# A change to a kernel

A Trainium2 kernel in raw Bass. Each change is traced through the code before it is run; then its result is given, and at the end why.

## The inputs

The reference program's inputs, by name, type and shape:

~~~text
x: float32 [2, 128, 2048]
ctx_4096: float32 [2, 2048, 2048]
L0_xattn_x1_scale: float32 [1]
L0_xattn_x1_zp: float32 [1]
L0_xattn_x2_scale: float32 [1]
L0_xattn_x2_zp: float32 [1]
L0_attn_weight: float32 [2048, 2048]
L0_attn_mask: int32 [2048, 2048]
L0_ffn_gate_t: int32 [7168, 2048]
L0_ffn_up_t: int32 [7168, 2048]
L0_ffn_down_t: int32 [2048, 7168]
L0_ffn_gate_s: float32 [7168]
L0_ffn_up_s: float32 [7168]
L0_ffn_down_s: float32 [2048]
~~~

## The kernel

This version passes the check below.

~~~python
from contextlib import ExitStack
import concourse.bass as bass
from concourse import mybir
P = 128
D = 2048
B = 2
KT = D // P
FF = 7168
FT = FF // P
BANK = 512
NB = D // BANK
BLK = 32
NBLK = D // BLK
RAW = 8
CONV = 4
EPS = 1e-5
ROUND = 2.0 ** 23
QMAX = 255.0
XSCALE = 2.0 ** 10
ALU = mybir.AluOpType
ACT = mybir.ActivationFunctionType
F32 = mybir.dt.float32
F32R = mybir.dt.float32r
F16 = mybir.dt.float16
I32 = mybir.dt.int32
U8 = mybir.dt.uint8
AXX = mybir.AxisListType.X
CTX_TILES = B * KT
ATT_TILES = 2 * KT
GU_TILES = 2 * FT
EARLY = 4
LATE = 1
SPLIT = range(2, 15)
CHUNKS = FT // 4
DOWN_TILES = NB * CHUNKS
def perceiver_layer(nc, x, ctx, x1_scale, x1_zp, x2_scale, x2_zp, w_t, mask_t, gate, up, down,
                    gate_s, up_s, down_s, out):
    with ExitStack() as es:
        def sb(name, shape, dt):
            return es.enter_context(nc.sbuf_tensor(name, shape, dt))
        def sem(name):
            return es.enter_context(nc.semaphore(name))
        raw = sb("raw", [P, RAW, D], F32)
        conv = sb("conv", [P, CONV, D], F16)
        X = sb("X", [P, B, D], F32)
        L = sb("L", [P, B, D], F32)
        xt16 = sb("xt16", [P, KT * 2 * B * P], F16)
        q1t = xt16[:, :].rearrange("p (b k s r) -> p b k s r", b=B, k=KT, s=2)
        xnt = xt16[:, :].rearrange("p (k s r) -> p k s r", k=KT, s=2)
        xt32 = sb("xt32", [P, KT, B * P], F32)
        ident = sb("ident", [P, P], F32)
        gate_lo, up_lo, gate_sum, up_sum, silu, h32 = (xt32[:, 2 * n:2 * n + 2, :] for n in range(6))
        gs = sb("gs", [P, FT], F32)
        us = sb("us", [P, FT], F32)
        blk_tot = sb("blk_tot", [P, KT * 2], F32)
        blk_on_t = sb("blk_on_t", [P, 2, BLK], F32)
        blk_on = sb("blk_on", [P, NBLK], F32)
        stats = sb("stats", [P, B, NB * 6], F32)
        small = sb("small", [P, 48], F32)
        with ExitStack() as scope:
            q8 = scope.enter_context(nc.sbuf_tensor("q8", [P, CONV + B, D], U8))
            ctx8 = [q8[:, s, :] for s in range(CONV)]
            x8 = [q8[:, CONV + b, :] for b in range(B)]
        with ExitStack() as scope:
            w_hi, w_lo = (scope.enter_context(nc.sbuf_tensor(name, [P, 2, D], F32R)) for name in ("w_hi", "w_lo"))
            xt_hi, xt_lo = (scope.enter_context(nc.sbuf_tensor(name, [P, len(SPLIT), B * P], F32R))
                            for name in ("xt_hi", "xt_lo"))
        hid = sb("hid", [P, FT, 2, B * P], F16)
        def col(n):
            return small[:, n:n + 1]
        s1, z1, s2, z2, r1, r2, zc2, dz2, s12, cdz, gmax, umax, gall, uall, fscale, finv, epsc, tmpc = map(col, range(18))
        mean_var = [small[:, 20 + 2 * b:22 + 2 * b] for b in range(B)]
        std = [col(24 + b) for b in range(B)]
        rstd = [col(26 + b) for b in range(B)]
        newt = [col(28 + b) for b in range(B)]
        shift = col(32)
        rowsum = [col(30 + b) for b in range(B)]
        bank = [es.enter_context(nc.psum_tensor(f"bank{n}", [P, BANK], F32)) for n in range(8)]
        scalars_in = sem("scalars_in")
        x_in = [sem(f"x_in{b}") for b in range(B)]
        scales_in = sem("scales_in")
        down_s_in = sem("down_s_in")
        raw_in = [sem(f"raw_in{s}") for s in range(RAW)]
        out_done_early = sem("out_done_early")
        out_done_last = sem("out_done_last")
        ident_ready = sem("ident_ready")
        step = sem("step")
        const_ready = sem("const_ready")
        var_ready = sem("var_ready")
        std_ready = sem("std_ready")
        norm_ready = sem("norm_ready")
        act_norm_ready = sem("act_norm_ready")
        shift_ready = sem("shift_ready")
        q_affine = sem("q_affine")
        q_ready = sem("q_ready")
        transposed = sem("transposed")
        hi_ready = sem("hi_ready")
        lo_ready = sem("lo_ready")
        fp32_ready = sem("fp32_ready")
        ctx_quantised = sem("ctx_quantised")
        conv_ready = sem("conv_ready")
        early_ready = sem("early_ready")
        conv_used = sem("conv_used")
        sum_done = sem("sum_done")
        mask_read = sem("mask_read")
        mask_step = sem("mask_step")
        weight_ready = sem("weight_ready")
        w_hi_ready = sem("w_hi_ready")
        w_lo_ready = sem("w_lo_ready")
        x_hi_ready = sem("x_hi_ready")
        weight_used = sem("weight_used")
        max_ready = sem("max_ready")
        max_all = sem("max_all")
        scale_ready = sem("scale_ready")
        gate_done = sem("gate_done")
        up_done = sem("up_done")
        gate_lo_ready = sem("gate_lo_ready")
        up_lo_ready = sem("up_lo_ready")
        gate_sum_ready = sem("gate_sum_ready")
        up_sum_ready = sem("up_sum_ready")
        silu_ready = sem("silu_ready")
        prod_ready = sem("prod_ready")
        high_ready = sem("high_ready")
        hidden_ready = sem("hidden_ready")
        down_ready = sem("down_ready")
        down_used = sem("down_used")
        down_row0 = sem("down_row0")
        scaled_sum = sem("scaled_sum")
        out_ready = sem("out_ready")
        down_scale = L[:, 0, :]
        def q1t_at(b, j, h):
            return (bank[4 + j][:, :].rearrange("p (m r) -> p m r", m=4), q1t[:, b, 4 * j:4 * j + 4, h, :])
        def xnt_at(b, j, h):
            return (bank[4 * b + j][:, :].rearrange("p (m r) -> p m r", m=4),
                    xnt[:, 4 * j:4 * j + 4, h, b * P:(b + 1) * P])
        block = es.enter_context(nc.Block())
        @block.sync
        def _(sp):
            sp.dma_start(X[:, 0, :], x[0]).then_inc(x_in[0], 16)
            for dst, src in ((s1, x1_scale), (z1, x1_zp), (s2, x2_scale), (z2, x2_zp)):
                sp.dma_start(dst, src.partition_broadcast(P)).then_inc(scalars_in, 16)
            sp.dma_start(X[:, 1, :], x[1]).then_inc(x_in[1], 16)
            def ctx_round(i, first):
                for s in range(RAW):
                    if not first:
                        sp.wait_ge(ctx_quantised, (i - 1) * RAW + s + 1)
                    sp.dma_start(raw[:, s, :], ctx[i * RAW + s]).then_inc(raw_in[s], 16)
            ctx_round(0, True)
            with sp.Fori(1, CTX_TILES // RAW) as i:
                ctx_round(i, False)
            def load_mask(k, s):
                sp.dma_start(raw[:, s, :].bitcast(I32), mask_t[k]).then_inc(raw_in[s], 16)
            def load_weights(k, s):
                sp.dma_start(raw[:, s, :], w_t[k]).then_inc(raw_in[s], 16)
            def load_mask_again(k, s):
                sp.wait_ge(mask_read, k - 3)
                load_mask(k, s)
            def load_weights_again(k, s, first):
                sp.wait_ge(*((weight_used, k - 3) if first else (w_lo_ready, k * 2 - 2 * (3 + SPLIT.start))))
                load_weights(k, s)
            for load, k, s in ((load_mask, 0, 0), (load_mask, 1, 2), (load_weights, 0, 1), (load_mask, 2, 4),
                               (load_weights, 1, 3), (load_mask, 3, 6), (load_weights, 2, 5)):
                sp.wait_ge(ctx_quantised, CTX_TILES - RAW + s + 1)
                load(k, s)
            load_mask_again(4, 0)
            sp.wait_ge(ctx_quantised, CTX_TILES)
            load_weights(3, 7)
            for k in range(4, 8):
                load_mask_again(k + 1, 2 * ((k + 1) % 4))
                load_weights_again(k, 2 * (k % 4) + 1, k - 4 < SPLIT.start)
            with sp.Fori(2, KT // 4 - 1) as i:
                for m in range(4):
                    load_mask_again(i * 4 + (m + 1), 2 * ((m + 1) % 4))
                    load_weights_again(i * 4 + m, 2 * m + 1, False)
            for k in range(KT - 4, KT):
                if k + 1 < KT:
                    load_mask_again(k + 1, 2 * ((k + 1) % 4))
                load_weights_again(k, 2 * (k % 4) + 1, False)
            sp.dma_start(gs[:, :], gate_s).then_inc(scales_in, 16)
            sp.dma_start(us[:, :], up_s).then_inc(scales_in, 16)
            def gu_round(i, first):
                for s in range(RAW):
                    f = i * (RAW // 2) + s // 2
                    if not first:
                        sp.wait_ge(conv_ready, (i - 1) * RAW + (CTX_TILES - EARLY) + s + 1)
                    else:
                        k = KT - RAW // 2 + s // 2
                        if s % 2 == 0:
                            sp.wait_ge(mask_read, k + 1)
                        elif k in SPLIT:
                            sp.wait_ge(w_lo_ready, 2 * (k - SPLIT.start + 1))
                        else:
                            sp.wait_ge(weight_used, k + 1)
                    src = gate[f] if s % 2 == 0 else up[f]
                    sp.dma_start(raw[:, s, :].bitcast(I32), src).then_inc(raw_in[s], 16)
            gu_round(0, True)
            for s in range(RAW):
                f = (RAW + s) // 2
                if s < EARLY:
                    sp.wait_ge(early_ready, s + 1)
                else:
                    sp.wait_ge(conv_ready, CTX_TILES - EARLY + s + 1)
                src = gate[f] if s % 2 == 0 else up[f]
                sp.dma_start(raw[:, s, :].bitcast(I32), src).then_inc(raw_in[s], 16)
            with sp.Fori(2, GU_TILES // RAW) as i:
                gu_round(i, False)
            def down_round(i, first):
                for s in range(RAW):
                    if first:
                        sp.wait_ge(conv_ready, CTX_TILES + GU_TILES - EARLY - RAW + s + 1)
                    else:
                        sp.wait_ge(down_ready, (i - 1) * RAW + s + 1)
                    sp.dma_start(raw[:, s, :].bitcast(I32), down[i * RAW + s]).then_inc(raw_in[s], 16)
            down_round(0, True)
            with sp.Fori(1, DOWN_TILES // RAW) as i:
                down_round(i, False)
            for b in range(B):
                sp.wait_ge(out_ready, (NB - 1) * B + b + 1)
                q = NB - 1
                sp.dma_start(out[b, :, q * BANK:(q + 1) * BANK],
                             X[:, b, q * BANK:(q + 1) * BANK]).then_inc(out_done_last, 16)
            sp.wait_ge(out_done_early, 16 * (NB - 1) * B)
            sp.wait_ge(out_done_last, 16 * B)
        @block.gpsimd
        def _(pool):
            nc.gpsimd.memset(ident[:, :], 0.0).then_inc(ident_ready, 1)
            pool.wait_ge(ident_ready, 1)
            nc.gpsimd.affine_select(out=ident[:, :], in_=ident[:, :], compare_op=ALU.not_equal, fill=1.0,
                                    base=0, pattern=[[-1, P]], channel_multiplier=1).then_inc(ident_ready, 1)
            pool.wait_ge(max_ready, 2)
            nc.gpsimd.partition_all_reduce(small[:, 12:14], small[:, 10:12], P,
                                           bass.bass_isa.ReduceOp.max).then_inc(max_all, 1)
            pool.wait_ge(transposed, 4 * 6)
            pool.dma_start(down_scale, down_s.partition_broadcast(P)).then_inc(down_s_in, 16)
            for q in range(NB - 1):
                for b in range(B):
                    pool.wait_ge(out_ready, q * B + b + 1)
                    pool.dma_start(out[b, :, q * BANK:(q + 1) * BANK],
                                   X[:, b, q * BANK:(q + 1) * BANK]).then_inc(out_done_early, 16)
        @block.tensor
        def _(pe):
            pe.wait_ge(ident_ready, 2)
            norms = [[(norm_ready, j + 1) for j in range(NB)],
                     [(norm_ready, 5), (norm_ready, 6), (act_norm_ready, 1), (act_norm_ready, 2)],
                     [(norm_ready, 6 + j + 1) for j in range(NB)],
                     [(norm_ready, 10 + j + 1) for j in range(NB)]]
            def transposes(b, lo_bank, n=None):
                for j in range(NB):
                    if n is not None:
                        pe.wait_ge(*norms[n][j])
                    for m in range(4):
                        k = 4 * j + m
                        last = nc.tensor.transpose(bank[lo_bank + j][:, m * P:(m + 1) * P],
                                                   L[:, b, k * P:(k + 1) * P], ident[:, :])
                    last.then_inc(transposed, 1)
            def stage1_bank(b, k, slot, j, start, stop):
                for h in range(2):
                    last = nc.tensor.matmul(bank[4 * b + j][:, :], q1t[:, b, k, h, :],
                                            conv[:, slot, j * BANK:(j + 1) * BANK],
                                            start=start and h == 0, stop=stop and h == 1)
                return last
            def stage1_tile(b, k, slot, start):
                for j in range(NB):
                    last = stage1_bank(b, k, slot, j, start, False)
                last.then_inc(conv_used, 1)
            def stage1(b, between):
                c = b * KT
                pe.wait_ge(conv_ready, c + 1)
                stage1_tile(b, 0, c % CONV, True)
                with pe.Fori(0, 2) as i:
                    for m in range(1, 1 + CONV):
                        pe.wait_ge(conv_ready, i * CONV + (c + m + 1))
                        stage1_tile(b, i * CONV + m, (c + m) % CONV, False)
                between()
                for k in range(1 + 2 * CONV, KT - LATE):
                    pe.wait_ge(conv_ready, c + k + 1)
                    stage1_tile(b, k, (c + k) % CONV, False)
                for j in range(NB):
                    for k in range(KT - LATE, KT):
                        if j == 0:
                            pe.wait_ge(conv_ready, c + k + 1)
                        last = stage1_bank(b, k, (c + k) % CONV, j, False, k == KT - 1)
                        if j == NB - 1:
                            last.then_inc(conv_used, 1)
                        elif k == KT - 1:
                            last.then_inc(sum_done, 1)
            def transpose_q1():
                pe.wait_ge(q_ready, 2)
                transposes(1, 4)
            pe.wait_ge(q_ready, 1)
            transposes(0, 4)
            pe.wait_ge(lo_ready, 4)
            stage1(0, transpose_q1)
            pe.wait_ge(lo_ready, 8)
            stage1(1, lambda: transposes(0, 0, 0))
            def stage2_bank(k, b, j):
                out, rows, cols = bank[4 * b + j][:, :], slice(b * P, (b + 1) * P), slice(j * BANK, (j + 1) * BANK)
                if k in SPLIT:
                    for xs, ws in ((xt_hi, w_hi), (xt_lo, w_hi), (xt_hi, w_lo)):
                        last = nc.tensor.matmul(out, xs[:, k - SPLIT.start, rows], ws[:, k % 2, cols],
                                                start=False, stop=False)
                    return last
                return nc.tensor.matmul(out, xt32[:, k, rows], raw[:, (2 * k + 1) % RAW, cols],
                                        start=k == 0, stop=k == KT - 1)
            def weights_are_there(k, h):
                if k in SPLIT:
                    pe.wait_ge(w_lo_ready, 2 * (k - SPLIT.start) + h + 1)
                else:
                    pe.wait_ge(weight_ready, NB + 2 * k - 1 + h)
            def stage2_row_tile(k, b):
                for j in range(NB):
                    if b == 0 and k > 0 and j % 2 == 0:
                        weights_are_there(k, j // 2)
                    last = stage2_bank(k, b, j)
                    if k == KT - 1:
                        last.then_inc(sum_done, 1)
                return last
            pe.wait_ge(fp32_ready, 4)
            for j in range(NB):
                if j == NB - 1:
                    transposes(1, 4, 1)
                pe.wait_ge(weight_ready, j + 1)
                stage2_bank(0, 0, j)
            pe.wait_ge(fp32_ready, 8)
            stage2_row_tile(0, 1).then_inc(weight_used, 1)
            for k in range(1, KT - 2):
                for b in range(B):
                    last = stage2_row_tile(k, b)
                last.then_inc(weight_used, 1)
            stage2_row_tile(KT - 2, 0)
            stage2_row_tile(KT - 1, 0)
            for j in range(NB):
                for k in (KT - 2, KT - 1):
                    last = stage2_bank(k, 1, j)
                    if j == NB - 1:
                        last.then_inc(weight_used, 1)
                    elif k == KT - 1:
                        last.then_inc(sum_done, 1)
            transposes(0, 0, 2)
            def gate_up_part(j, g, rows):
                for k in range(KT):
                    last = nc.tensor.matmul(bank[2 * j + g][:, :].rearrange("p (h r) -> p h r", h=2)[:, :, rows],
                                            conv[:, (2 * j + g) % CONV, k * P:(k + 1) * P],
                                            xnt[:, k, :, rows],
                                            start=k == 0 and rows.start == 0, stop=k == KT - 1,
                                            skip_group_check=rows.stop - rows.start < B * P)
                return last
            def gate_up(f, j, free):
                for g, done in enumerate((gate_done, up_done)):
                    pe.wait_ge(conv_ready, 2 * f + (CTX_TILES - EARLY + g + 1))
                    if free:
                        pe.wait_ge(gate_sum_ready if g == 0 else up_sum_ready, f - 3)
                    gate_up_part(j, g, slice(0, B * P)).then_inc(done, 1)
            row0, row1 = slice(0, P), slice(P, 2 * P)
            pe.wait_ge(lo_ready, 12)
            for n in range(3):
                pe.wait_ge(early_ready, n + 1)
                gate_up_part(n // 2, n % 2, row0)
            transposes(1, 4, 3)
            pe.wait_ge(early_ready, 4)
            gate_up_part(1, 1, row0)
            pe.wait_ge(lo_ready, 16)
            for n in range(4):
                gate_up_part(n // 2, n % 2, row1).then_inc(gate_done if n % 2 == 0 else up_done, 1)
            for j in range(2, 4):
                gate_up(j, j, False)
            with pe.Fori(1, FT // 4) as i:
                for j in range(4):
                    gate_up(i * 4 + j, j, True)
            def down_chunk(q, c, n, slot, start, stop):
                pe.wait_ge(down_ready, n + 1)
                for b in range(B):
                    for m in range(4):
                        for h in range(2):
                            last = nc.tensor.matmul(bank[2 * q + b][:, :],
                                                    hid[:, c * 4 + m, h, b * P:(b + 1) * P],
                                                    conv[:, slot, m * BANK:(m + 1) * BANK],
                                                    start=start and m == 0 and h == 0,
                                                    stop=stop and m == 3 and h == 1)
                    if stop and b == 0:
                        last.then_inc(down_row0, 1)
                last.then_inc(down_used, 1)
            pe.wait_ge(hidden_ready, FT - 3)
            for q in range(NB):
                n0 = q * CHUNKS
                down_chunk(q, 0, n0, n0 % CONV, True, False)
                with pe.Fori(0, (CHUNKS - 2) // CONV) as i:
                    for m in range(1, 1 + CONV):
                        down_chunk(q, i * CONV + m, i * CONV + (n0 + m), (n0 + m) % CONV, False, False)
                pe.wait_ge(hidden_ready, FT)
                down_chunk(q, CHUNKS - 1, n0 + CHUNKS - 1, (n0 + CHUNKS - 1) % CONV, False, True)
        @block.scalar
        def _(act):
            def root(n, b):
                act.wait_ge(var_ready, n + 1)
                nc.scalar.activation(std[b], newt[b], ACT.Sqrt).then_inc(std_ready, 1)
            def quantise_affine(b):
                act.wait_ge(q_affine, 2 * b + 1)
                nc.scalar.activation(x8[b], L[:, b, :], ACT.Identity, bias=z1, scale=r1).then_inc(q_affine, 1)
            def high_halves(n, at, b):
                for j in range(NB):
                    act.wait_ge(transposed, n + j + 1)
                    src, to = at(b, j, 0)
                    nc.scalar.activation(to, src, ACT.Copy).then_inc(hi_ready, 1)
            def context_round(i, first=False):
                for s in range(RAW):
                    act.wait_ge(raw_in[s], i * 16 + 16)
                    if not (first and s < CONV):
                        act.wait_ge(conv_ready, i * RAW + (s - CONV + 1))
                    nc.scalar.activation(ctx8[s % CONV], raw[:, s, :], ACT.Identity, bias=z2,
                                         scale=r2).then_inc(ctx_quantised, 1)
            act.wait_ge(const_ready, 1)
            root(0, 0)
            quantise_affine(0)
            high_halves(0, q1t_at, 0)
            context_round(0, True)
            root(1, 1)
            quantise_affine(1)
            context_round(1)
            high_halves(4, q1t_at, 1)
            context_round(2)
            root(2, 0)
            context_round(3)
            def fp32_copies(n, b):
                for j in range(NB):
                    act.wait_ge(transposed, n + j + 1)
                    nc.scalar.activation(xt32[:, 4 * j:4 * j + 4, b * P:(b + 1) * P],
                                         bank[4 * b + j][:, :].rearrange("p (m r) -> p m r", m=4),
                                         ACT.Copy).then_inc(fp32_ready, 1)
            def mask_sum(k, round, m):
                act.wait_ge(raw_in[2 * m], round * 16 + 16 * (1 + CTX_TILES // RAW))
                for c in range(2):
                    cols = slice(c * D // 2, (c + 1) * D // 2)
                    last = nc.scalar.activation(raw[:, 2 * m, cols], raw[:, 2 * m, cols].bitcast(I32), ACT.Copy,
                                                accum_out=blk_tot[:, bass.ds(k * 2 + c, 1)])
                last.then_inc(mask_read, 1)
            fp32_copies(8, 0)
            mask_sum(0, 0, 0)
            mask_sum(1, 0, 1)
            root(3, 1)
            act.wait_ge(shift_ready, 1)
            for j in range(NB // 2, NB):
                nc.scalar.activation(L[:, 1, j * BANK:(j + 1) * BANK], X[:, 1, j * BANK:(j + 1) * BANK],
                                     ACT.Identity, bias=shift, scale=rstd[1]).then_inc(act_norm_ready, 1)
            fp32_copies(12, 1)
            def x_high(lo, hi):
                nc.scalar.activation(xt_hi[:, lo - SPLIT.start:hi - SPLIT.start, :], xt32[:, lo:hi, :],
                                     ACT.Copy).then_inc(x_hi_ready, 1)
            def weights_high(k, m, first):
                for h in range(2):
                    half = slice(h * D // 2, (h + 1) * D // 2)
                    act.wait_ge(weight_ready, k * 2 + (NB - 1 + h))
                    if h == 0 and not first:
                        act.wait_ge(weight_used, k - 1)
                    nc.scalar.activation(w_hi[:, m % 2, half], raw[:, 2 * m + 1, half], ACT.Copy).then_inc(w_hi_ready, 1)
            act.wait_ge(fp32_ready, 8)
            x_high(SPLIT.start, 8)
            mask_sum(2, 0, 2)
            for k in range(2, 4):
                mask_sum(k + 1, (k + 1) // 4, (k + 1) % 4)
                weights_high(k, k % 4, True)
            x_high(8, SPLIT.stop)
            with act.Fori(1, KT // 4 - 1) as i:
                for m in range(4):
                    mask_sum(i * 4 + (m + 1), i + (m + 1) // 4, (m + 1) % 4)
                    weights_high(i * 4 + m, m, False)
            for k in range(KT - 4, KT):
                if k + 1 < KT:
                    mask_sum(k + 1, (k + 1) // 4, (k + 1) % 4)
                if k in SPLIT:
                    weights_high(k, k % 4, False)
            def early_tile(n):
                act.wait_ge(raw_in[n], 16 * (1 + (CTX_TILES + ATT_TILES) // RAW))
                nc.scalar.activation(conv[:, n, :], raw[:, n, :].bitcast(I32), ACT.Copy).then_inc(early_ready, 1)
            early_tile(0)
            early_tile(1)
            root(4, 0)
            high_halves(16, xnt_at, 0)
            early_tile(2)
            early_tile(3)
            root(5, 1)
            high_halves(20, xnt_at, 1)
            def hidden_act(f, j, free):
                scale = bass.ds(f, 1)
                act.wait_ge(gate_done, f + 1)
                if free:
                    act.wait_ge(gate_sum_ready, f - 1)
                    act.wait_ge(up_sum_ready, f - 1)
                nc.scalar.activation(gate_lo[:, j % 2, :], bank[2 * j][:, B * P:], ACT.Copy).then_inc(gate_lo_ready, 1)
                act.wait_ge(up_done, f + 1)
                nc.scalar.activation(up_lo[:, j % 2, :], bank[2 * j + 1][:, B * P:], ACT.Copy,
                                     scale=us[:, scale]).then_inc(up_lo_ready, 1)
                act.wait_ge(gate_sum_ready, f + 1)
                if free:
                    act.wait_ge(prod_ready, f - 1)
                nc.scalar.activation(silu[:, j % 2, :], gate_sum[:, j % 2, :], ACT.Silu,
                                     scale=gs[:, scale]).then_inc(silu_ready, 1)
            act.wait_ge(scale_ready, 1)
            for j in range(4):
                hidden_act(j, j, j >= 2)
            with act.Fori(1, FT // 4 - 1) as i:
                for j in range(4):
                    hidden_act(i * 4 + j, j, True)
            for j in range(3):
                hidden_act(FT - 4 + j, j, True)
            def down_tile(i, s, first):
                act.wait_ge(raw_in[s], i * 16 + 16 * (1 + (CTX_TILES + ATT_TILES + GU_TILES) // RAW))
                if first and s < CONV:
                    act.wait_ge(gate_done if s % 2 == 0 else up_done, FT - 1 + s // 2)
                else:
                    act.wait_ge(down_used, i * RAW + (s - CONV + 1))
                nc.scalar.activation(conv[:, s % CONV, :], raw[:, s, :].bitcast(I32),
                                     ACT.Copy).then_inc(down_ready, 1)
            down_tile(0, 0, True)
            down_tile(0, 1, True)
            hidden_act(FT - 1, 3, True)
            for s in range(2, RAW):
                down_tile(0, s, True)
            with act.Fori(1, DOWN_TILES // RAW) as i:
                for s in range(RAW):
                    down_tile(i, s, False)
        @block.vector
        def _(dve):
            count = [0]
            def then(ins):
                count[0] += 1
                ins.then_inc(step, 1)
                dve.wait_ge(step, count[0])
            vec = nc.vector
            dve.wait_ge(scalars_in, 64)
            vec.reciprocal(r1, s1)
            vec.reciprocal(r2, s2)
            vec.tensor_tensor(s12, s1, s2, ALU.mult)
            then(vec.tensor_scalar(zc2, z2, 0.0, QMAX, ALU.max, ALU.min))
            then(vec.tensor_scalar(zc2, zc2, ROUND, None, ALU.add))
            then(vec.tensor_scalar(zc2, zc2, ROUND, None, ALU.subtract))
            then(vec.tensor_tensor(dz2, z2, zc2, ALU.subtract))
            then(vec.tensor_tensor(cdz, s12, dz2, ALU.mult))
            vec.tensor_copy(tmpc, s12).then_inc(const_ready, 1)
            def stats_of(b, j):
                return vec.bn_stats(stats[:, b, 6 * j:6 * j + 6], X[:, b, j * BANK:(j + 1) * BANK])
            def variance(b):
                then(vec.bn_aggr(mean_var[b], stats[:, b, :]))
                vec.tensor_scalar(newt[b], mean_var[b][:, 1:2], EPS, None, ALU.add).then_inc(var_ready, 1)
            def inverse_root(n, b, scale):
                dve.wait_ge(std_ready, n + 1)
                then(vec.reciprocal(rstd[b], std[b]))
                then(vec.tensor_tensor(std[b], rstd[b], rstd[b], ALU.mult))
                then(vec.tensor_tensor(std[b], std[b], newt[b], ALU.mult))
                then(vec.tensor_scalar(std[b], std[b], -0.5 * scale, 1.5 * scale, ALU.mult, ALU.add))
                then(vec.tensor_tensor(rstd[b], rstd[b], std[b], ALU.mult))
            def normalised(b, cols):
                return vec.tensor_scalar(L[:, b, cols], X[:, b, cols], mean_var[b][:, 0:1], rstd[b],
                                         ALU.subtract, ALU.mult)
            def normalise(n, b, scale):
                inverse_root(n, b, scale)
                for j in range(NB):
                    normalised(b, slice(j * BANK, (j + 1) * BANK)).then_inc(norm_ready, 1)
            def low_halves(n, at, b):
                for j in range(NB):
                    dve.wait_ge(hi_ready, n + j + 1)
                    src, to = at(b, j, 1)
                    high = at(b, j, 0)[1]
                    vec.tensor_tensor(to, src, high, ALU.subtract).then_inc(lo_ready, 1)
            def quantise_x(b):
                dve.wait_ge(x_in[b], 16)
                for j in range(NB):
                    last = stats_of(b, j)
                then(last)
                variance(b)
                inverse_root(b, b, 1.0)
                normalised(b, slice(0, D)).then_inc(q_affine, 1)
                dve.wait_ge(q_affine, 2 * b + 2)
                vec.tensor_scalar(L[:, b, :], x8[b], z1, None, ALU.subtract).then_inc(q_ready, 1)
                dve.wait_ge(q_ready, b + 1)
                then(vec.reduce_sum(rowsum[b], L[:, b, :], AXX))
                then(vec.tensor_tensor(rowsum[b], rowsum[b], cdz, ALU.mult))
                then(vec.tensor_scalar(X[:, b, :], X[:, b, :], rowsum[b], None, ALU.subtract))
            def context_round(i, first, slots=range(RAW)):
                for s in slots:
                    dve.wait_ge(ctx_quantised, i * RAW + (s + 1))
                    if not (first and s < CONV):
                        dve.wait_ge(conv_used, i * RAW + (s - CONV + 1))
                    vec.tensor_scalar(conv[:, s % CONV, :], ctx8[s % CONV], zc2, None,
                                      ALU.subtract).then_inc(conv_ready, 1)
            def residual_bank(n, b, j, scale):
                dve.wait_ge(sum_done, n + j)
                cols = slice(j * BANK, (j + 1) * BANK)
                then(vec.scalar_tensor_tensor(X[:, b, cols], bank[4 * b + j][:, :], scale, X[:, b, cols],
                                              ALU.mult, ALU.add))
                stats_of(b, j)
            def residual(n, b, scale, last_done, between={}, first=0):
                cols = [slice(j * BANK, (j + 1) * BANK) for j in range(NB)]
                added = {}
                for j in range(first, NB + 1):
                    if j < NB:
                        dve.wait_ge(*((sum_done, n + j) if j < NB - 1 or not last_done else last_done))
                        vec.scalar_tensor_tensor(X[:, b, cols[j]], bank[4 * b + j][:, :], scale, X[:, b, cols[j]],
                                                 ALU.mult, ALU.add).then_inc(step, 1)
                        count[0] += 1
                        added[j] = count[0]
                    if j > first:
                        dve.wait_ge(step, added[j - 1])
                        last = stats_of(b, j - 1)
                    if j in between and j < NB:
                        between[j]()
                then(last)
                variance(b)
                if NB in between:
                    between[NB]()
            quantise_x(0)
            low_halves(0, q1t_at, 0)
            context_round(0, True)
            quantise_x(1)
            context_round(1, False)
            low_halves(4, q1t_at, 1)
            context_round(2, False, range(0, 4))
            residual(1, 0, s12, (conv_used, KT))
            context_round(2, False, range(4, RAW))
            normalise(2, 0, 1.0)
            context_round(3, False)
            def blocks_on(k):
                dve.wait_ge(mask_read, k + 1)
                vec.tensor_scalar(blk_on_t[:, :, :], blk_tot[:, bass.ds(k * 2, 2)].unsqueeze(2).to_broadcast([P, 2, BLK]),
                                  0.0, None, ALU.is_gt).then_inc(mask_step, 1)
                dve.wait_ge(mask_step, k * 2 + 1)
                vec.transpose(blk_on[:, :], blk_on_t[:, :, :].rearrange("p c n -> p (c n)")).then_inc(mask_step, 1)
                dve.wait_ge(mask_step, k * 2 + 2)
            def mask_weights(s, lo, hi):
                w = raw[:, s, :].rearrange("p (n c) -> p n c", c=BLK)[:, lo:hi, :]
                on = blk_on[:, lo:hi].unsqueeze(2).to_broadcast([P, hi - lo, BLK])
                vec.tensor_tensor(w, w, on, ALU.mult).then_inc(weight_ready, 1)
            def mask_weights_0(*banks):
                dve.wait_ge(raw_in[1], 16 * (1 + CTX_TILES // RAW))
                for j in banks:
                    mask_weights(1, j * BANK // BLK, (j + 1) * BANK // BLK)
            def masked_tile(k, round, m):
                blocks_on(k)
                dve.wait_ge(raw_in[2 * m + 1], round * 16 + 16 * (1 + CTX_TILES // RAW))
                mask_weights(2 * m + 1, 0, NBLK // 2)
                mask_weights(2 * m + 1, NBLK // 2, NBLK)
            def split_tile(k, round, m):
                masked_tile(k, round, m)
                for h in range(2):
                    half = slice(h * D // 2, (h + 1) * D // 2)
                    dve.wait_ge(w_hi_ready, k * 2 - (2 * SPLIT.start - 1 - h))
                    vec.tensor_tensor(w_lo[:, m % 2, half], raw[:, 2 * m + 1, half],
                                      w_hi[:, m % 2, half].bitcast(F32), ALU.subtract).then_inc(w_lo_ready, 1)
            def x_low(n, lo, hi):
                dve.wait_ge(x_hi_ready, n + 1)
                parts = slice(lo - SPLIT.start, hi - SPLIT.start)
                vec.tensor_tensor(xt_lo[:, parts, :], xt32[:, lo:hi, :], xt_hi[:, parts, :].bitcast(F32), ALU.subtract)
            residual(4, 1, s12, (conv_used, 2 * KT),
                     {1: lambda: blocks_on(0), 3: lambda: mask_weights_0(0, 1), NB: lambda: mask_weights_0(2)})
            inverse_root(3, 1, 1.0)
            vec.tensor_scalar(shift, mean_var[1][:, 0:1], rstd[1], -1.0, ALU.mult, ALU.mult).then_inc(shift_ready, 1)
            for j in range(NB // 2):
                normalised(1, slice(j * BANK, (j + 1) * BANK)).then_inc(norm_ready, 1)
            mask_weights_0(3)
            masked_tile(1, 0, 1)
            x_low(0, SPLIT.start, 8)
            split_tile(2, 0, 2)
            split_tile(3, 0, 3)
            x_low(1, 8, SPLIT.stop)
            with dve.Fori(1, KT // 4 - 1) as i:
                for m in range(4):
                    split_tile(i * 4 + m, i, m)
            for k in range(KT - 4, KT):
                (split_tile if k in SPLIT else masked_tile)(k, k // 4, k % 4)
            def gate_up_tile(f, i, j, g, free):
                s = 2 * j + g
                dve.wait_ge(raw_in[s], i * 16 + 16 * (1 + (CTX_TILES + ATT_TILES) // RAW))
                if free:
                    dve.wait_ge(gate_done if g == 0 else up_done, f - 1)
                vec.tensor_copy(conv[:, s % CONV, :], raw[:, s, :].bitcast(I32)).then_inc(conv_ready, 1)
            def hidden_tile(f, j):
                dve.wait_ge(gate_lo_ready, f + 1)
                vec.tensor_tensor(gate_sum[:, j % 2, :], bank[2 * j][:, 0:B * P], gate_lo[:, j % 2, :],
                                  ALU.add).then_inc(gate_sum_ready, 1)
                dve.wait_ge(up_lo_ready, f + 1)
                vec.scalar_tensor_tensor(up_sum[:, j % 2, :], bank[2 * j + 1][:, 0:B * P], us[:, bass.ds(f, 1)],
                                         up_lo[:, j % 2, :], ALU.mult, ALU.add).then_inc(up_sum_ready, 1)
                dve.wait_ge(up_sum_ready, f + 1)
                dve.wait_ge(silu_ready, f + 1)
                vec.tensor_tensor(h32[:, j % 2, :], up_sum[:, j % 2, :], silu[:, j % 2, :],
                                  ALU.mult).then_inc(prod_ready, 1)
                dve.wait_ge(prod_ready, f + 1)
                high, low = (hid[:, bass.ds(f, 1), h, :].rearrange("p a r -> p (a r)") for h in range(2))
                vec.tensor_copy(high, h32[:, j % 2, :]).then_inc(high_ready, 1)
                dve.wait_ge(high_ready, f + 1)
                vec.tensor_tensor(low, h32[:, j % 2, :], high, ALU.subtract).then_inc(hidden_ready, 1)
            dve.wait_ge(scales_in, 32)
            vec.tensor_reduce(gmax, gs[:, :], AXX, ALU.max, apply_absolute_value=True).then_inc(max_ready, 1)
            vec.tensor_reduce(umax, us[:, :], AXX, ALU.max, apply_absolute_value=True).then_inc(max_ready, 1)
            residual_bank(7, 0, 0, 1.0)
            residual_bank(7, 0, 1, 1.0)
            residual(7, 0, 1.0, None, first=2)
            normalise(4, 0, XSCALE)
            residual_bank(11, 1, 0, 1.0)
            low_halves(8, xnt_at, 0)
            residual(11, 1, 1.0, (weight_used, KT), first=1)
            normalise(5, 1, XSCALE)
            low_halves(12, xnt_at, 1)
            dve.wait_ge(max_all, 1)
            then(vec.tensor_scalar(fscale, gall, uall, float(D) ** 2, ALU.mult, ALU.mult))
            then(vec.tensor_scalar(fscale, fscale, 1e-30, 1e30, ALU.max, ALU.min))
            then(vec.tensor_scalar(fscale.bitcast(I32), fscale.bitcast(I32), 0x7F800000, None, ALU.bitwise_and))
            then(vec.tensor_scalar(finv, fscale, 2.0 ** -14, None, ALU.mult))
            then(vec.reciprocal(fscale, finv))
            then(vec.tensor_scalar(gs[:, :], gs[:, :], 1.0 / XSCALE, None, ALU.mult))
            vec.tensor_scalar(us[:, :], us[:, :], fscale, 1.0 / XSCALE, ALU.mult, ALU.mult).then_inc(scale_ready, 1)
            for j in range(2, 4):
                for g in range(2):
                    gate_up_tile(j, 0, j, g, True)
                hidden_tile(j - 2, j - 2)
            with dve.Fori(1, FT // 4) as i:
                for j in range(4):
                    for g in range(2):
                        gate_up_tile(i * 4 + j, i, j, g, True)
                    hidden_tile(i * 4 + (j - 2), (j - 2) % 4)
            for f in range(FT - 2, FT):
                hidden_tile(f, f % 4)
            dve.wait_ge(down_s_in, 16)
            then(vec.tensor_scalar(down_scale, down_scale, finv, None, ALU.mult))
            for q in range(NB):
                cols = slice(q * BANK, (q + 1) * BANK)
                for b in range(B):
                    if b == 0:
                        dve.wait_ge(down_row0, q + 1)
                    else:
                        dve.wait_ge(down_used, (q + 1) * CHUNKS)
                    part = L[:, 1, b * BANK:(b + 1) * BANK]
                    then(vec.tensor_tensor(part, bank[2 * q + b][:, :], down_scale[:, cols], ALU.mult))
                    vec.tensor_tensor(X[:, b, cols], X[:, b, cols], part, ALU.add).then_inc(out_ready, 1)
def kernel(x, ctx_4096, L0_xattn_x1_scale, L0_xattn_x1_zp, L0_xattn_x2_scale, L0_xattn_x2_zp,
           L0_attn_weight, L0_attn_mask, L0_ffn_gate_t, L0_ffn_up_t, L0_ffn_down_t,
           L0_ffn_gate_s, L0_ffn_up_s, L0_ffn_down_s):
    import numpy as np
    import concourse.bacc as bacc
    from concourse import mybir as mb
    from concourse.bass_utils import run_bass_kernel_spmd
    def tiles_of_up(w):
        w = np.asarray(w).reshape(FT, P, KT, P).transpose(0, 3, 2, 1)
        return np.ascontiguousarray(w).reshape(FT, P, D)
    down = np.asarray(L0_ffn_down_t).T.reshape(CHUNKS, 4, P, NB, BANK).transpose(3, 0, 2, 1, 4)
    mask = np.asarray(L0_attn_mask).T.reshape(KT, P // BLK, BLK, 2, NBLK // 2, BLK).transpose(0, 1, 4, 3, 2, 5)
    data = {
        "x": np.asarray(x),
        "ctx": np.asarray(ctx_4096).reshape(CTX_TILES, P, D),
        "x1_scale": np.asarray(L0_xattn_x1_scale), "x1_zp": np.asarray(L0_xattn_x1_zp),
        "x2_scale": np.asarray(L0_xattn_x2_scale), "x2_zp": np.asarray(L0_xattn_x2_zp),
        "w_t": np.ascontiguousarray(np.asarray(L0_attn_weight).T).reshape(KT, P, D),
        "mask_t": np.ascontiguousarray(mask).reshape(KT, P, D),
        "gate": tiles_of_up(L0_ffn_gate_t),
        "up": tiles_of_up(L0_ffn_up_t),
        "down": np.ascontiguousarray(down).reshape(DOWN_TILES, P, D),
        "gate_s": np.ascontiguousarray(np.asarray(L0_ffn_gate_s).reshape(FT, P).T),
        "up_s": np.ascontiguousarray(np.asarray(L0_ffn_up_s).reshape(FT, P).T),
        "down_s": np.asarray(L0_ffn_down_s),
    }
    nc = bacc.Bacc("TRN2", target_bir_lowering=False, num_devices=1)
    args = [nc.dram_tensor(f"in_{name}", a.shape, mb.dt.from_np(a.dtype), kind="ExternalInput").ap()
            for name, a in data.items()]
    out = nc.dram_tensor("out", (B, P, D), mb.dt.float32, kind="ExternalOutput").ap()
    perceiver_layer(nc, *args, out)
    result = run_bass_kernel_spmd(nc, [{f"in_{name}": a for name, a in data.items()}], core_ids=[0])
    return result.results[0]["out"]
~~~

## The check

Each version is built for the chip and then run in the instruction-level simulator with its race detector on. The run must end, and the outputs must be finite and agree with the reference within bounds. A version can fail by a data race, a semaphore race, a deadlock, NaN or inf, wrong values, a read of memory that it has not written, or a refusal by the build. The simulator fills memory that was never written with NaN and refuses most reads of bytes that still belong to an earlier tile.

## Change 1, to the kernel above

~~~diff
--- before.py
+++ after.py
@@ -73,6 +73,8 @@
         std = [col(24 + b) for b in range(B)]
         rstd = [col(26 + b) for b in range(B)]
         newt = [col(28 + b) for b in range(B)]
+        half_var = [col(33 + b) for b in range(B)]
+        root_step = [col(35 + b) for b in range(B)]
         shift = col(32)
         rowsum = [col(30 + b) for b in range(B)]
         bank = [es.enter_context(nc.psum_tensor(f"bank{n}", [P, BANK], F32)) for n in range(8)]
@@ -81,6 +83,7 @@
         scales_in = sem("scales_in")
         down_s_in = sem("down_s_in")
         raw_in = [sem(f"raw_in{s}") for s in range(RAW)]
+        last_half_in = sem("last_half_in")
         out_done_early = sem("out_done_early")
         out_done_last = sem("out_done_last")
         ident_ready = sem("ident_ready")
@@ -109,6 +112,8 @@
         w_lo_ready = sem("w_lo_ready")
         x_hi_ready = sem("x_hi_ready")
         weight_used = sem("weight_used")
+        x2_copied = sem("x2_copied")
+        x2_read = sem("x2_read")
         max_ready = sem("max_ready")
         max_all = sem("max_all")
         scale_ready = sem("scale_ready")
@@ -172,10 +177,14 @@
                 for m in range(4):
                     load_mask_again(i * 4 + (m + 1), 2 * ((m + 1) % 4))
                     load_weights_again(i * 4 + m, 2 * m + 1, False)
-            for k in range(KT - 4, KT):
-                if k + 1 < KT:
-                    load_mask_again(k + 1, 2 * ((k + 1) % 4))
+            for k in range(KT - 4, KT - 2):
+                load_mask_again(k + 1, 2 * ((k + 1) % 4))
                 load_weights_again(k, 2 * (k % 4) + 1, False)
+            load_weights_again(KT - 2, RAW - 3, False)
+            load_mask_again(KT - 1, RAW - 2)
+            sp.wait_ge(w_lo_ready, 2 * (KT - 4 - SPLIT.start))
+            sp.dma_start(raw[:, RAW - 1, 0:D // 2], w_t[KT - 1][:, 0:D // 2]).then_inc(raw_in[RAW - 1], 16)
+            sp.dma_start(raw[:, RAW - 1, D // 2:], w_t[KT - 1][:, D // 2:]).then_inc(last_half_in, 16)
             sp.dma_start(gs[:, :], gate_s).then_inc(scales_in, 16)
             sp.dma_start(us[:, :], up_s).then_inc(scales_in, 16)
             def gu_round(i, first):
@@ -323,19 +332,26 @@
                 stage2_bank(0, 0, j)
             pe.wait_ge(fp32_ready, 8)
             stage2_row_tile(0, 1).then_inc(weight_used, 1)
-            for k in range(1, KT - 2):
+            for k in range(1, KT - 3):
                 for b in range(B):
                     last = stage2_row_tile(k, b)
                 last.then_inc(weight_used, 1)
+                if KT - 3 - NB <= k:
+                    j = k - (KT - 3 - NB)
+                    nc.tensor.matmul(bank[j][:, :], ident[:, :], X[:, 0, j * BANK:(j + 1) * BANK],
+                                     start=False, stop=False)
+            stage2_row_tile(KT - 3, 0)
+            for j in range(NB // 2):
+                stage2_bank(KT - 3, 1, j)
             stage2_row_tile(KT - 2, 0)
             stage2_row_tile(KT - 1, 0)
             for j in range(NB):
-                for k in (KT - 2, KT - 1):
-                    last = stage2_bank(k, 1, j)
+                for k in (KT - 3, KT - 2, KT - 1):
+                    if k > KT - 3 or j >= NB // 2:
+                        last = stage2_bank(k, 1, j)
                     if j == NB - 1:
                         last.then_inc(weight_used, 1)
-                    elif k == KT - 1:
-                        last.then_inc(sum_done, 1)
+                last = last if j == NB - 1 else last.then_inc(sum_done, 1)
             transposes(0, 0, 2)
             def gate_up_part(j, g, rows):
                 for k in range(KT):
@@ -464,17 +480,21 @@
                 for m in range(4):
                     mask_sum(i * 4 + (m + 1), i + (m + 1) // 4, (m + 1) % 4)
                     weights_high(i * 4 + m, m, False)
-            for k in range(KT - 4, KT):
-                if k + 1 < KT:
+            for k in range(KT - 4, KT - 1):
+                if k + 2 < KT:
                     mask_sum(k + 1, (k + 1) // 4, (k + 1) % 4)
                 if k in SPLIT:
                     weights_high(k, k % 4, False)
+            mask_sum(KT - 1, KT // 4 - 1, 3)
             def early_tile(n):
                 act.wait_ge(raw_in[n], 16 * (1 + (CTX_TILES + ATT_TILES) // RAW))
                 nc.scalar.activation(conv[:, n, :], raw[:, n, :].bitcast(I32), ACT.Copy).then_inc(early_ready, 1)
+            for j in range(NB):
+                act.wait_ge(x2_read, j + 1)
+                nc.scalar.activation(X[:, 0, j * BANK:(j + 1) * BANK], bank[j][:, :], ACT.Copy).then_inc(x2_copied, 1)
+            root(4, 0)
             early_tile(0)
             early_tile(1)
-            root(4, 0)
             high_halves(16, xnt_at, 0)
             early_tile(2)
             early_tile(3)
@@ -542,13 +562,13 @@
             def variance(b):
                 then(vec.bn_aggr(mean_var[b], stats[:, b, :]))
                 vec.tensor_scalar(newt[b], mean_var[b][:, 1:2], EPS, None, ALU.add).then_inc(var_ready, 1)
+                vec.tensor_scalar(half_var[b], mean_var[b][:, 1:2], EPS, -0.5, ALU.add, ALU.mult)
             def inverse_root(n, b, scale):
                 dve.wait_ge(std_ready, n + 1)
                 then(vec.reciprocal(rstd[b], std[b]))
-                then(vec.tensor_tensor(std[b], rstd[b], rstd[b], ALU.mult))
-                then(vec.tensor_tensor(std[b], std[b], newt[b], ALU.mult))
-                then(vec.tensor_scalar(std[b], std[b], -0.5 * scale, 1.5 * scale, ALU.mult, ALU.add))
-                then(vec.tensor_tensor(rstd[b], rstd[b], std[b], ALU.mult))
+                vec.tensor_scalar(std[b], rstd[b], scale, None, ALU.mult)
+                then(vec.scalar_tensor_tensor(root_step[b], rstd[b], rstd[b], half_var[b], ALU.mult, ALU.mult))
+                then(vec.scalar_tensor_tensor(rstd[b], root_step[b], 1.5, std[b], ALU.add, ALU.mult))
             def normalised(b, cols):
                 return vec.tensor_scalar(L[:, b, cols], X[:, b, cols], mean_var[b][:, 0:1], rstd[b],
                                          ALU.subtract, ALU.mult)
@@ -638,6 +658,8 @@
                 blocks_on(k)
                 dve.wait_ge(raw_in[2 * m + 1], round * 16 + 16 * (1 + CTX_TILES // RAW))
                 mask_weights(2 * m + 1, 0, NBLK // 2)
+                if isinstance(k, int) and k == KT - 1:
+                    dve.wait_ge(last_half_in, 16)
                 mask_weights(2 * m + 1, NBLK // 2, NBLK)
             def split_tile(k, round, m):
                 masked_tile(k, round, m)
@@ -692,9 +714,12 @@
             dve.wait_ge(scales_in, 32)
             vec.tensor_reduce(gmax, gs[:, :], AXX, ALU.max, apply_absolute_value=True).then_inc(max_ready, 1)
             vec.tensor_reduce(umax, us[:, :], AXX, ALU.max, apply_absolute_value=True).then_inc(max_ready, 1)
-            residual_bank(7, 0, 0, 1.0)
-            residual_bank(7, 0, 1, 1.0)
-            residual(7, 0, 1.0, None, first=2)
+            for j in range(NB):
+                dve.wait_ge(sum_done, 7 + j)
+                vec.bn_stats(stats[:, 0, 6 * j:6 * j + 6], bank[j][:, :]).then_inc(x2_read, 1)
+            dve.wait_ge(x2_read, NB)
+            variance(0)
+            dve.wait_ge(x2_copied, NB)
             normalise(4, 0, XSCALE)
             residual_bank(11, 1, 0, 1.0)
             low_halves(8, xnt_at, 0)
~~~

### Trace

1. Hunks in order.
 - `small` gains columns 33-36 (`half_var`, `root_step`).
 - New semaphores: `last_half_in`, `x2_copied`, `x2_read`.
 - SP: weights 14 load before mask 15, and weights 15 (slot 7) split into two halves on two semaphores.
 - PE: tile 13 of row 1 is divided between two places. Four identity matmuls add X[:,0] into banks 0-3.
 - ACT: `mask_sum(15)` moves behind `weights_high(14)`. Four copies bank[j] -> X[:,0], and `root(4, 0)` goes ahead of the early tiles.
 - DVE: an extra op in `variance`, a rewritten `inverse_root`, a wait in `masked_tile`, and row-0 residual replaced by `bn_stats` on PSUM.

2. Columns. Existing: 0-17, mean_var 20-23, std 24-25, rstd 26-27, newt 28-29, rowsum 30-31, shift 32. New ones are 33, 34, 35, 36 of 48. No overlap.

3. SP tail. The loop now covers k=12,13: masks 13,14 into slots 2,4, weights 12,13 into slots 1,3. Then weights 14 go to slot RAW-3=5, which is 2*(14%4)+1, waiting `w_lo_ready` 18, i.e. tiles 2..10; slot 5 held tile 10. Mask 15 goes to slot 6 after `mask_read` 12, so mask 11 is read. Slot 7 waits `w_lo_ready` 2*(12-2)=20, tiles 2..11; it held tile 11. The old wait was 15*2-10=20, the same.

4. Could the second half of slot 7 be read too early? The two DMAs may complete in either order, but each has its own semaphore. DVE for k=15 waits `raw_in[7]`, masks blocks 0..31 (columns 0-1023), then `last_half_in` 16, then masks 32..63. The `isinstance` guard lets only the Python k=15 through. Full increments of 16 mean landed data, as the Trainium skill's DMA page states. `raw_in[7]` still gains 16 for this tile, so later round constants hold. The next load of slot 7 waits `weight_used` 16, behind all of this.

5. ACT mask order: k=12 gives mask_sum(13), weights_high(12); k=13 gives mask_sum(14), weights_high(13); k=14 gives 16<16 false, weights_high(14). Then mask_sum(15,3,3), the same arguments as the old 15//4, 15%4. Is there a cycle? weights_high(14) needs `weight_ready` 31,32, from DVE masked_tile(14), which needs `mask_read` 15, already given. It also needs `weight_used` 13. PE gives 1 after tile 0 and one each for k=1..12, total 13, without needing tile 14. DVE split_tile(14) finishes after weights_high(14), then blocks_on(15) gets mask_read 16. No cycle.

6. PE counts. `range(1, 13)` covers k=1..12. Tile 13 row 0 waits both halves of its weights; row 1 banks 0,1 follow. Final loop: j=0,1 do k=14,15; j=2 does 13,14,15; j=3 does 13,14,15, each incrementing `weight_used`: 14,15,16. So KT=16 arrives on the very last matmul. At j=0, k=13 computes nothing, yet no increment is attached there; the stale `last` is replaced before `sum_done`. `sum_done`: 3+3 from stage 1, 4 on row 0 (7..10), then 11,12,13 for row 1. The DVE waits 7+j and 11+j fit.

7. Are tile 13's halves still in w_hi/w_lo slot 1 when j=2,3 read them late? The next odd tile, 15, is not in SPLIT, so nothing rewrites slot 1. Slot 0 is rewritten for tile 14 after `weight_used` 13, when tile 12 is finished on both rows. Raw slots of split tiles are not read by PE. `hid`, which overlays them, is first written after `gate_done`, later in PE order. Closed.

8. Identity matmuls: k=9,10,11,12 give j=0,1,2,3. ident.T @ X[:,0,cols] = X, fp32 both, [128,128] by [128,512], one bank. The `start=False` falls between start at k=0 and stop at k=15 of the row-0 group, so it accumulates on set bits, as the Trainium skill's PSUM page describes. Who wrote X[:,0]? DVE `residual(1, 0, ...)`, whose every add was waited on through `step` before `normalise(2, 0, ...)`; PE waited its `norm_ready` 1..4 for the transposes. Ordered. Scale was 1.0, so the sum is the same value.

9. ACT writes X[:,0] afterwards. Could a PE read still be pending? `sum_done` 7+j sits on a k=15 matmul, later than all four identity matmuls, and matmuls complete in program order. DVE waits it, then `x2_read`, then ACT. DVE's old reads of X[:,0] also precede `x2_read`. Closed.

10. PSUM collisions. DVE reads bank j, increments `x2_read` on completion, and ACT copies bank j while DVE is on bank j+1 or beyond. PE is in banks 4-7 for row 1. PE returns to banks 0-3 with transposes(0,0,2), gated by `norm_ready` 7+, issued only after `x2_copied` 4. The same wait covers DVE reading the copied X. Both engines may read PSUM and each reads one PSUM tensor.

11. Statistics. `bn_stats` on 512 elements per bank, `dve.wait_ge(x2_read, NB)` before `bn_aggr`: the four stats are complete. `var_ready` count 5 meets `root(4, 0)`. ACT reaches it after four copies that need only x2_read, and DVE needs std_ready 5: no cycle. The early tiles come later on ACT, but PE needs them only after the row-0 transposes and `lo_ready` 12; `high_halves(16)` still precedes tiles 2,3 as before.

12. `inverse_root`. half_var = (var+eps)*-0.5; root_step = r*r*half_var; rstd = (root_step+1.5)*(r*scale). The old result was r*scale*(1.5-0.5*r*r*v): identical algebra. Is half_var read before it lands? It precedes `then(vec.reciprocal(...))`, whose completion is waited on, and VectorE is strict FIFO by the Trainium skill. The std write precedes the waited root_step op, so it has landed too. std's next ACT write waits a later `var_ready`. newt is now read only by ACT, with std_ready waited before its rewrite. half_var is only DVE's.

13. Row 1 afterwards: `residual_bank(11, 1, 0)` reads bank 4 after sum_done 11, while PE is in 5-7; the last bank waits weight_used 16. Matches step 6.

14. Weighed: no fault found. The riskiest new access is ACT overwriting X[:,0] from PSUM, which the identity matmuls and DVE also read; `act.wait_ge(x2_read, j + 1)` behind `sum_done`, and `dve.wait_ge(x2_copied, NB)`, close both sides. The forecast is a pass.

Verdict before the run: it passes the check (chance of passing: 91 in 100).

### Result

The version passed the check.

## Why change 1 passed

A near version failed with a data race:

~~~text
PsumBankConflict: PSUM bank conflict (core 0): Activation READ(bank0) and the earlier DVE READ(bank0) both use PSUM bank 0, partitions 0-31, and nothing orders them: the earlier instruction is DVE instruction #215 and engine Activation is only synchronized with DVE instructions through #211.
Prior Instruction I-4931 : DVE BNStats wait:S[sum_done]>=7 out=[dt.float32@stats_set:[[48, 128], [1, 6]]] in=[dt.float32@bank0_set:[[512, 128], [1, 512]]] 
Current Instruction I-4207 : ACT Activation wait:S[sum_done]>=7 out=[dt.float32@X_set:[[4096, 128], [1, 512]]] in=[dt.float32@bank0_set:[[512, 128], [1, 512]], 0, 1, 0] func=ActivationFunctionType.Copy  update:S[x2_copied]++1
~~~

From that version to this one:

~~~diff
--- before.py
+++ after.py
@@ -114,4 +114,5 @@
         weight_used = sem("weight_used")
         x2_copied = sem("x2_copied")
+        x2_read = sem("x2_read")
         max_ready = sem("max_ready")
         max_all = sem("max_all")
@@ -490,5 +491,5 @@
                 nc.scalar.activation(conv[:, n, :], raw[:, n, :].bitcast(I32), ACT.Copy).then_inc(early_ready, 1)
             for j in range(NB):
-                act.wait_ge(sum_done, 7 + j)
+                act.wait_ge(x2_read, j + 1)
                 nc.scalar.activation(X[:, 0, j * BANK:(j + 1) * BANK], bank[j][:, :], ACT.Copy).then_inc(x2_copied, 1)
             root(4, 0)
@@ -716,6 +717,6 @@
             for j in range(NB):
                 dve.wait_ge(sum_done, 7 + j)
-                last = vec.bn_stats(stats[:, 0, 6 * j:6 * j + 6], bank[j][:, :])
-            then(last)
+                vec.bn_stats(stats[:, 0, 6 * j:6 * j + 6], bank[j][:, :]).then_inc(x2_read, 1)
+            dve.wait_ge(x2_read, NB)
             variance(0)
             dve.wait_ge(x2_copied, NB)
~~~

The weakest place is the pair of reads of banks 0-3 at the end of row 0. VectorE takes `vec.bn_stats(stats[:, 0, 6 * j:6 * j + 6], bank[j][:, :])`, while ScalarE copies the same `bank[j]` into `X[:, 0, ...]`. Two reads need an order as well: the Trainium skill's PSUM page says that two engines on one bank and quadrant at once collide, reads against reads included, and the message applies a rule of that kind.

This version orders them. `bn_stats` carries `.then_inc(x2_read, 1)`, and ScalarE waits `act.wait_ge(x2_read, j + 1)`, so its copy of bank j starts after that bank's statistics are read.

The near version had `act.wait_ge(sum_done, 7 + j)` there. Its message shows both instructions, I-4931 (BNStats) and I-4207 (Activation), waiting `S[sum_done]>=7`: PE released both, and nothing ordered one against the other on bank 0. Its `then(last)` made only VectorE wait, which does not hold ScalarE back.

The later accesses are closed too. `dve.wait_ge(x2_copied, NB)` precedes `normalise(4, 0, XSCALE)`, whose `norm_ready` increments release PE's transposes back into banks 0-3. The identity matmuls that read `X[:, 0]` stand before the `sum_done` matmuls in PE's program order.

The trace in hindsight. The forecast was right. Step 10 decided it: DVE increments `x2_read` on completion, and ACT copies bank j only afterwards. That is the order whose absence the near version's message reports. The last step names the overwrite of `X[:, 0]` as the riskiest access rather than the shared bank read, but the line it quotes, `act.wait_ge(x2_read, j + 1)`, closes both.

Recounted: `sum_done` reaches 6, then 10, then 13; `weight_used` reaches 13, then 16; the identity matmuls fall at k = 9 to 12; the slot 5 and 7 waits are 18 and 20.

One clause is loose: step 10 puts PE in banks 4-7, but `sum_done` 7 fires after bank 0 of row 0, so PE may still be writing banks 1-3 while DVE reads bank 0. That does not matter, because each read of bank j waits for the last matmul into bank j, so the step's conclusion holds. The pass also agrees with steps 5 and 11, which found no cycle, and with the algebra in step 12. Behaviour on the chip was not run.

To carry over. When a change makes a second engine read a PSUM bank, check for a semaphore between the two readers themselves; a shared wait on the matmul's completion orders each after PE but not against the other.
